# A change to a kernel

A Trainium2 kernel in Tile for eight cores. Each change is traced through the code before it is run; then its result is given, and at the end why.

## The inputs

From the reference program:

~~~python
kernel_name = 'mk_recurrent_d1_jaxref_r4_aa4fe6'
_drawn_inputs = setup_float32
def setup_float32(seed: int=0):
    np.random.seed(seed)
    _w = jnp.asarray
    def _L0_attn_setup():
        import jax, jax.numpy as jnp
        import numpy as np
        D_MODEL = 512
        N_HEADS = 16
        SEQ_LEN = 512
        BATCH = 2
        BIAS_MAX = 8.0
        def alibi_bias(n_heads, seq_len, dtype):
            pos = jnp.arange(1 - seq_len, 1, dtype=dtype)
            m = jnp.arange(1, n_heads + 1, dtype=dtype) * (BIAS_MAX / n_heads)
            slopes = 1.0 / 2.0 ** m
            return pos[None, :] * slopes[:, None]
        key = jax.random.key(0)
        k1, k2, k3 = jax.random.split(key, 3)
        s = 1.0 / np.sqrt(D_MODEL)
        x = jax.random.normal(k1, (BATCH, SEQ_LEN, D_MODEL), dtype=jnp.float32)
        Wqkv = jax.random.normal(k2, (3 * D_MODEL, D_MODEL), dtype=jnp.float32) * s
        b_qkv = jnp.zeros((3 * D_MODEL,), dtype=jnp.float32)
        Wout = jax.random.normal(k3, (D_MODEL, D_MODEL), dtype=jnp.float32) * s
        b_out = jnp.zeros((D_MODEL,), dtype=jnp.float32)
        return {'x': x, 'Wqkv': Wqkv, 'b_qkv': b_qkv, 'Wout': Wout, 'b_out': b_out}
    _L0_attn_in = _L0_attn_setup()
    def _L0_ffn_setup():
        import jax, jax.numpy as jnp
        import numpy as np
        DIM = 512
        HIDDEN = 2048
        NUM_EXPERTS = 2
        BATCH, SEQ = (4, 256)
        key = jax.random.key(0)
        k1, k2, k3, k4 = jax.random.split(key, 4)
        x = jax.random.normal(k1, (BATCH, SEQ, DIM), dtype=jnp.float32)
        w_router = jax.random.normal(k2, (NUM_EXPERTS, DIM), dtype=jnp.float32) * (1.0 / np.sqrt(DIM))
        w_fc = jax.random.normal(k3, (NUM_EXPERTS, HIDDEN, DIM), dtype=jnp.float32) * (1.0 / np.sqrt(DIM))
        w_proj = jax.random.normal(k4, (NUM_EXPERTS, DIM, HIDDEN), dtype=jnp.float32) * (1.0 / np.sqrt(HIDDEN))
        return {'x': x, 'w_router': w_router, 'w_fc': w_fc, 'w_proj': w_proj}
    _L0_ffn_in = _L0_ffn_setup()
    _d = {'L0_attn_x': _L0_attn_in['x'], 'L0_attn_Wqkv': _L0_attn_in['Wqkv'], 'L0_attn_b_qkv': _L0_attn_in['b_qkv'], 'L0_attn_Wout': _L0_attn_in['Wout'], 'L0_attn_b_out': _L0_attn_in['b_out'], 'L0_ffn_w_router': _L0_ffn_in['w_router'], 'L0_ffn_w_fc': _L0_ffn_in['w_fc'], 'L0_ffn_w_proj': _L0_ffn_in['w_proj']}
    _x0 = _d['L0_attn_x']
    _d['L0_attn_x'] = jax.random.normal(jax.random.fold_in(jax.random.key(0), 1), (8, 512, 512), dtype=_x0.dtype)
    del _x0
    return _d
def setup_float32(seed=0):
    import zlib
    import numpy as np
    out = dict(_drawn_inputs(seed))
    spreads = {'L0_attn_b_qkv': (0.0, 0.1), 'L0_attn_b_out': (0.0, 0.1)}
    factors = {}
    for name, (base, spread) in spreads.items():
        noise = np.random.default_rng([zlib.crc32(name.encode()), seed]).standard_normal(out[name].shape)
        drawn = base * np.exp(spread * noise) if base else spread * noise
        out[name] = jnp.asarray(drawn.astype(out[name].dtype))
    for name, factor in factors.items():
        out[name] = (out[name] * factor).astype(out[name].dtype)
    return out
def setup_inputs():
    return {k: jnp.asarray(v).astype(jnp.bfloat16) for k, v in setup_float32(0).items()}
~~~

## The kernel

This version passes the check below.

~~~python
import numpy as np
import concourse.bass as bass
from concourse import mybir
from concourse.kernels.custom_comms.operand import get_peer_info
from concourse.libnrt import PhysicalAddress
from concourse.replica_groups import logical_to_physical_core_id
BF = mybir.dt.bfloat16
F32 = mybir.dt.float32
F16 = mybir.dt.float16
I32 = mybir.dt.int32
ACT = mybir.ActivationFunctionType
ALU = mybir.AluOpType
AX = mybir.AxisListType
ET = mybir.EngineType
H = 16
NS = 576
def input_shard_spec():
    return {"L0_attn_x": (("core_a", "core_b", "hbm"), None, None)}
def _qwidth(h):
    return 128 if h < 2 else 256 if h < 4 else 512
def _exp_pieces():
    cols, table = {}, []
    for h in range(H):
        slope = 2.0 ** (-(h + 1) * 0.5)
        R = _qwidth(h)
        for kt in range(4):
            for a in range(0, 512, R):
                if a + R <= 128 * kt:
                    continue
                cols[h, kt, a] = len(table)
                k = 128 * kt + np.arange(128)
                table.append(slope * (k - (a + R / 2)))
    return cols, np.stack(table, 1).astype(np.float32)
EXP = {0: 0, 1: 0, 3: 1, 4: 1}
SLOT = {0: 0, 1: 128, 3: 320, 4: 448}
TBLK = {0: [0, 4], 1: [0, 1, 3, 4], 2: [0, 1, 2, 3, 4], 3: [0, 1, 2, 3, 4]}
def kernel(tc, ins, outs):
    nc = tc.nc
    x, wqkv, bqkv = ins["L0_attn_x"], ins["L0_attn_Wqkv"], ins["L0_attn_b_qkv"]
    wout, bout = ins["L0_attn_Wout"], ins["L0_attn_b_out"]
    wr, wfc, wproj = ins["L0_ffn_w_router"], ins["L0_ffn_w_fc"], ins["L0_ffn_w_proj"]
    out = outs[0]
    V, S, G, PE = nc.vector, nc.scalar, nc.gpsimd, nc.tensor
    ecols, etab = _exp_pieces()
    NE = etab.shape[1]
    p = np.arange(128)
    tok = p[:, None] + 128 * np.arange(4)[None, :]
    blk = np.stack([p, 128 + p, 256 + p % 64, 320 + p, 448 + p], 1)
    thr = np.tile(64.0 * np.arange(9)[None, :], (128, 1))
    slopes = np.tile((2.0 ** (-0.5 * np.arange(1, 17)))[None, :], (128, 1))
    f32c = np.concatenate([etab, 575.0 - tok, blk, thr, slopes, tok], 1).astype(np.float32)
    f16c = np.concatenate([np.eye(128), (p[:, None] < p[None, :])], 1).astype(np.float16)
    f32d = nc.inline_tensor(f32c, name="f32c")
    f16d = nc.inline_tensor(f16c, name="f16c")
    from contextlib import ExitStack
    with ExitStack() as st:
        cst = st.enter_context(tc.sbuf_pool(name="cst", bufs=1))
        wrk = st.enter_context(tc.sbuf_pool(name="wrk", bufs=2))
        psum = st.enter_context(tc.psum_pool(name="psum", bufs=1))
        def ps(tag, bufs, dtype=F32, shape=(128, 512)):
            return psum.tile(list(shape), dtype, name=tag, tag=tag, bufs=bufs)
        x_sb = cst.tile([128, 4, 512], BF, name="x_sb")
        for t in range(4):
            (nc.sync if t % 2 == 0 else S).dma_start(out=x_sb[:, t, :], in_=x[0, t * 128 : (t + 1) * 128, :])
        fc = cst.tile([128, f32c.shape[1]], F32, name="fc")
        hc = cst.tile([128, f16c.shape[1]], F16, name="hc")
        bqk = cst.tile([8, 128], BF, name="bqk")
        wr2 = cst.tile([2, 512], BF, name="wr2")
        brow = cst.tile([1, 1024], BF, name="brow")
        idb = cst.tile([128, 128], BF, name="idb")
        pm = cst.tile([2, 128], BF, name="pm")
        ones16 = cst.tile([128, 128], F16, name="ones16")
        onesb = cst.tile([128, 128], BF, name="onesb")
        zrow = cst.tile([128, 512], BF, name="zrow")
        sched = tc.manual_schedule(engines={ET.PE, ET.Pool, ET.SP})
        sched.__enter__()
        G.dma_start(out=wr2[:], in_=wr[:, :])
        G.dma_start(out=bqk[:], in_=bqkv[0:1024].rearrange("(t p) -> t p", p=128))
        G.memset(pm[:], 1.0)
        G.affine_select(out=pm[:], in_=pm[:], pattern=[[0, 128]], compare_op=ALU.is_ge, fill=-1.0, base=0, channel_multiplier=-1)
        G.memset(idb[:], 1.0)
        G.affine_select(out=idb[:], in_=idb[:], pattern=[[1, 128]], compare_op=ALU.is_equal, fill=0.0, base=0, channel_multiplier=-1)
        G.dma_start(out=brow[:, 0:512], in_=bqkv[1024:1536].unsqueeze(0))
        G.dma_start(out=hc[:], in_=f16d[:, :])
        G.dma_start(out=fc[:], in_=f32d[:, :])
        G.dma_start(out=brow[:, 512:1024], in_=bout[:].unsqueeze(0))
        G.memset(onesb[:], 1.0)
        G.memset(ones16[:], 1.0)
        G.memset(zrow[:], 0.0)
        keep = cst.tile([128, 1], F32, name="keep")
        G.memset(keep[:], 1.0)
        ebias = fc[:, 0:NE]
        c575 = fc[:, NE : NE + 4]
        cblk = fc[:, NE + 4 : NE + 9]
        cthr = fc[:, NE + 9 : NE + 18]
        cslope = fc[:, NE + 18 : NE + 34]
        cqpos = fc[:, NE + 34 : NE + 38]
        id16 = hc[:, 0:128]
        tri16 = hc[:, 128:256]
        epst = cst.tile([128, 1], F32, name="epst")
        V.memset(epst[:], 1e-5)
        warm = cst.tile([128, 512], BF, name="warm")
        V.memset(warm[:], 0.0)
        wact = cst.tile([128, 1], F32, name="wact")
        S.activation(out=wact[:], in_=epst[:], func=ACT.Sqrt)
        woT = cst.tile([128, 4, 512], BF, name="woT")
        wfT = cst.tile([128, 2 * 4 * 2048], BF, name="wfT")
        wpT = cst.tile([128, 2 * 16 * 512], BF, name="wpT")
        xs = cst.tile([128, 4, NS], BF, name="xs")
        qT_all = cst.tile([128, 2048], BF, name="qT")
        kT_all = cst.tile([128, 2048], BF, name="kT")
        qT = [qT_all[:, g * 512 : g * 512 + 512] for g in range(4)]
        kT = [kT_all[:, g * 512 : g * 512 + 512] for g in range(4)]
        v_sb = cst.tile([128, 4, 512], BF, name="v_sb")
        s_sb = cst.tile([128, 4, 512], BF, name="s_sb")
        ctxT_all = cst.tile([128, 2048], BF, name="ctxT")
        ctxT = [ctxT_all[:, g * 512 : g * 512 + 512] for g in range(4)]
        ppT = [cst.tile([128, 512], BF, name=f"ppT{b}") for b in range(5)]
        hw = cst.tile([128, 4], F32, name="hw")
        early = late = cst
        dpool = st.enter_context(tc.tile_pool(name="dram", bufs=1, space=bass.MemoryType.DRAM))
        xs_d = dpool.tile([NS, 512], BF, name="xs_d")
        r0 = cst.tile([128, 4096], BF, name="r0", tag="r0")
        r1 = cst.tile([128, 4096], BF, name="r1", tag="r1")
        wqT = [v.rearrange("p (k n) -> p k n", k=4) for v in (r0[:, 0:2048], r0[:, 2048:4096], r1[:, 0:2048])]
        xnTa = r1[:, 2048:4096].rearrange("p (k n) -> p k n", k=4)
        for i, a, b in ((0, 128, 256), (1, 128, 256), (2, 0, 512), (0, 256, 512), (1, 256, 512), (0, 0, 128), (1, 0, 128)):
            nc.sync.dma_start_transpose(out=wqT[i][:, :, a:b], in_=wqkv[i * 512 + a : i * 512 + b, :])
        wf4 = wfT[:].rearrange("p (e k n) -> p e k n", e=2, k=4)
        wp4 = wpT[:].rearrange("p (e j n) -> p e j n", e=2, j=16)
        def load_fc(e):
            for q in range(4):
                r = slice(q * 512, q * 512 + 512)
                nc.sync.dma_start_transpose(out=wf4[:, e, :, r], in_=wfc[e, r, :])
        def load_proj(e, qs=(0, 1, 2, 3)):
            for q in qs:
                r = slice(q * 512, q * 512 + 512)
                nc.sync.dma_start_transpose(out=wp4[:, e, q * 4 : q * 4 + 4, :], in_=wproj[e, :, r])
        load_fc(0)
        xn = early.tile([128, 4, 512], BF, name="xn")
        mv = early.tile([128, 4, 2], F32, name="mv")
        rstd = early.tile([128, 4], F32, name="rstd")
        for i in range(9):
            w = ps("av", 2)
            PE.matmul(w[:], lhsT=warm[:, 0:128], rhs=warm[:], start=True, stop=True)
        wdp = ps("s", 4)
        PE.matmul(wdp[:], lhsT=pm[:], rhs=wr2[:], start=True, stop=True)
        wd = wdp[:]
        bvb = cst.tile([128, 512], BF, name="bvb")
        bob = cst.tile([128, 512], BF, name="bob")
        bqkT = cst.tile([128, 8], F32, name="bqkT")
        def bn(t):
            st6 = wrk.tile([128, 6], F32, name="st6")
            V.bn_stats(out=st6[:], in_=x_sb[:, t, :])
            V.bn_aggr(out=mv[:, t, :], in_=st6[:])
            S.activation(out=rstd[:, t : t + 1], in_=mv[:, t, 1:2], func=ACT.Sqrt, bias=epst[:])
        tps = {}
        def norm(t):
            V.reciprocal(out=rstd[:, t : t + 1], in_=rstd[:, t : t + 1])
            V.tensor_scalar(
                out=xn[:, t, :], in0=x_sb[:, t, :], scalar1=mv[:, t, 0:1], scalar2=rstd[:, t : t + 1],
                op0=ALU.subtract, op1=ALU.mult,
            )
            tps[t] = tp = ps("hp", 2, BF)
            for k in range(4):
                PE.transpose(tp[:, k * 128 : (k + 1) * 128], xn[:, t, k * 128 : (k + 1) * 128], idb[:])
            for i in range(2):
                w = ps("av", 2)
                PE.matmul(w[:], lhsT=warm[:, 0:128], rhs=warm[:], start=True, stop=True)
        def tcopy(t):
            S.copy(out=xnTa[:, :, t * 128 : (t + 1) * 128], in_=tps[t][:].rearrange("p (k q) -> p k q", k=4))
        dl = early.tile([128, 4], F32, name="dl")
        e0 = early.tile([128, 4], F16, name="e0")
        ne0 = early.tile([128, 4], F32, name="ne0")
        sc = early.tile([128, 5], F32, name="sc")
        sci = early.tile([128, 5], I32, name="sci")
        eoi = cst.tile([128, 10], I32, name="eoi")
        sc16 = early.tile([128, 4], F16, name="sc16")
        dn = early.tile([128, 1], F32, name="dn")
        with tc.manual_schedule(engines={ET.DVE, ET.Activation}):
            bn(0)
            bn(1)
            norm(0)
            bn(2)
            tcopy(0)
            norm(1)
            bn(3)
            tcopy(1)
            norm(2)
            tcopy(2)
            norm(3)
            tcopy(3)
            for t in range(4):
                junk = wrk.tile([128, 512], F32, name="th")
                V.scalar_tensor_tensor(
                    out=junk[:], in0=x_sb[:, t, :], scalar=mv[:, t, 0:1], in1=wd[:], op0=ALU.subtract, op1=ALU.mult,
                    accum_out=dl[:, t : t + 1],
                )
            S.activation(out=wact[:], in_=rstd[:, 3:4], func=ACT.Exp)
            V.tensor_tensor(out=dl[:], in0=dl[:], in1=rstd[:], op=ALU.mult)
            V.tensor_scalar(out=e0[:], in0=dl[:], scalar1=0.0, scalar2=None, op0=ALU.is_ge)
            V.tensor_scalar(out=ne0[:], in0=dl[:], scalar1=0.0, scalar2=None, op0=ALU.is_lt)
            V.tensor_tensor(out=sc[:, 0:4], in0=ne0[:], in1=c575, op=ALU.mult)
        bps = ps("av", 2, BF)
        PE.transpose(bps[:, 0:8], bqk[:], idb[0:8, 0:8])
        V.tensor_copy(out=bqkT[:], in_=bps[:, 0:8])
        bb = ps("av", 2)
        PE.matmul(bb[:], lhsT=onesb[0:1, :], rhs=brow[:, 0:512], start=True, stop=True)
        S.copy(out=bvb[:], in_=bb[:])
        def val(t):
            a = ps("av", 2)
            for k in range(4):
                PE.matmul(a[:], lhsT=xnTa[:, k, t * 128 : (t + 1) * 128], rhs=wqT[2][:, k, :], start=k == 0, stop=k == 3)
            V.tensor_tensor(out=v_sb[:, t, :], in0=a[:], in1=bvb[:], op=ALU.add)
        def qk(g, parts=(0, 1)):
            for which in parts:
                dst = (qT, kT)[which]
                a = ps("hp", 2)
                o = g * 128
                for k in range(4):
                    PE.matmul(a[:], lhsT=wqT[which][:, k, o : o + 128], rhs=xnTa[:, k, :], start=k == 0, stop=k == 3)
                bc = bqkT[:, which * 4 + g : which * 4 + g + 1]
                V.tensor_scalar(out=dst[g], in0=a[:], scalar1=bc, scalar2=None, op0=ALU.add)
        def reload():
            with tc.If(emid == 1):
                nc.sync.dma_start(out=wfT[:, 0:8192], in_=wfT[:, 8192:16384])
                nc.sync.dma_start(out=wpT[:, 0:8192], in_=wpT[:, 8192:16384])
        scale = 32.0 ** -0.5
        fsum = cst.tile([128, 9], F32, name="fsum")
        pts = {}
        later = []
        def do_later(n):
            for f, c in later[:n]:
                f(c)
            del later[:n]
        pending = []
        def flush():
            while pending:
                pt = pending.pop()
                G.affine_select(
                    out=pt[:, :, 0:128], in_=pt[:, :, 0:128], pattern=[[0, 4], [1, 128]], compare_op=ALU.is_ge, fill=0.0,
                    base=0, channel_multiplier=-1,
                )
        def scores(g, kt):
            flush()
            q0 = 128 * kt
            pt = late.tile([128, 4, 512 - q0], BF, name=f"pt{kt}", bufs=2)
            sps = [ps("s", 4) for i in range(4)]
            for i in range(4):
                r = slice(32 * i, 32 * i + 32)
                PE.matmul(sps[i][:, q0:512], lhsT=kT[g][r, q0 : q0 + 128], rhs=qT[g][r, q0:512], start=True, stop=True)
            for i in range(4):
                h = 4 * g + i
                R = _qwidth(h)
                for a in range(0, 512, R):
                    lo, hi = max(a, q0), a + R
                    if hi <= lo:
                        continue
                    c = ecols[h, kt, a]
                    S.activation(
                        out=pt[:, i, lo - q0 : hi - q0], in_=sps[i][:, lo:hi], func=ACT.Exp, bias=ebias[:, c : c + 1], scale=scale
                    )
            pending.append(pt)
            pts[g, kt] = pt
        def av(g):
            flush()
            cp = ps("av", 2)
            dp = ps("av", 2)
            for kt in range(4):
                for i in range(4):
                    r = slice(32 * i, 32 * i + 32)
                    PE.matmul(dp[r, 128 * kt : 512], lhsT=onesb[:, 0:32], rhs=pts[g, kt][:, i, :], start=kt == 0, stop=kt == 3, tile_position=(0, 32 * i))
            for kt in range(4):
                for i in range(4):
                    h = 4 * g + i
                    r = slice(32 * i, 32 * i + 32)
                    PE.matmul(cp[r, 128 * kt : 512], lhsT=v_sb[:, kt, h * 32 : h * 32 + 32], rhs=pts[g, kt][:, i, :], start=kt == 0, stop=kt == 3, tile_position=(0, 32 * i))
            dsb = wrk.tile([128, 512], F32, name="dsb")
            csb = wrk.tile([128, 512], F32, name="csb")
            S.activation(out=dsb[:], in_=dp[:], func=ACT.Copy, accum_out=fsum[:, g : g + 1])
            S.copy(out=csb[:], in_=cp[:])
            def piece(c):
                r = slice(c * 128, c * 128 + 128)
                V.reciprocal(out=dsb[:, r], in_=dsb[:, r])
                G.tensor_tensor(out=ctxT[g][:, r], in0=csb[:, r], in1=dsb[:, r], op=ALU.mult)
            def total(c):
                junk = wrk.tile([128, 512], F32, name="csb")
                S.activation(out=junk[:], in_=dsb[:], func=ACT.Copy, accum_out=fsum[:, 4 + g : 5 + g])
            later.extend((piece, c) for c in range(4))
            later.append((total, 0))
        def exact_attention():
            iok = wrk.tile([128, 512], F32, name="th")
            G.iota(iok[:], pattern=[[1, 512]], base=0, channel_multiplier=0, allow_small_or_imprecise_dtypes=True)
            with tc.For_i(0, 4, 1) as g:
                kst = wrk.tile([128, 512], BF, name="lr", tag="lr")
                V.tensor_copy(out=kst[:], in_=kT_all[:, bass.ds(g * 512, 512)])
                vst = wrk.tile([128, 4, 128], BF, name="lm", tag="lm")
                V.tensor_copy(out=vst[:], in_=v_sb[:, :, bass.ds(g * 128, 128)])
                slp = wrk.tile([128, 4], F32, name="slp")
                V.tensor_copy(out=slp[:], in_=cslope[:, bass.ds(g * 4, 4)])
                with tc.For_i(0, 4, 1) as qt:
                    qst = wrk.tile([128, 128], BF, name="qst")
                    V.tensor_copy(out=qst[:], in_=qT_all[:, bass.ds(g * 512 + qt * 128, 128)])
                    qp = wrk.tile([128, 1], F32, name="qp")
                    V.tensor_copy(out=qp[:], in_=cqpos[:, bass.ds(qt, 1)])
                    cp = ps("av", 2)
                    for i in range(4):
                        r = slice(32 * i, 32 * i + 32)
                        sp = ps("s", 4)
                        PE.matmul(sp[:], lhsT=qst[r, :], rhs=kst[r, :], start=True, stop=True)
                        bt = wrk.tile([128, 512], F32, name="dsb")
                        V.tensor_scalar(out=bt[:], in0=iok[:], scalar1=qp[:], scalar2=-1e30, op0=ALU.is_gt, op1=ALU.mult)
                        V.scalar_tensor_tensor(out=bt[:], in0=iok[:], scalar=slp[:, i : i + 1], in1=bt[:], op0=ALU.mult, op1=ALU.add)
                        V.scalar_tensor_tensor(out=bt[:], in0=sp[:], scalar=scale, in1=bt[:], op0=ALU.mult, op1=ALU.add)
                        nm = wrk.tile([128, 1], F32, name="nm")
                        V.tensor_reduce(out=nm[:], in_=bt[:], axis=AX.X, op=ALU.max)
                        V.tensor_scalar(out=nm[:], in0=nm[:], scalar1=-1.0, scalar2=None, op0=ALU.mult)
                        den = wrk.tile([128, 1], F32, name="den")
                        S.activation(out=bt[:], in_=bt[:], func=ACT.Exp, bias=nm[:], accum_out=den[:])
                        V.reciprocal(out=den[:], in_=den[:])
                        pn = wrk.tile([128, 512], BF, name="u")
                        V.tensor_scalar(out=pn[:], in0=bt[:], scalar1=den[:], scalar2=None, op0=ALU.mult)
                        tp = ps("hp", 2, BF)
                        for kt in range(4):
                            PE.transpose(tp[:, kt * 128 : kt * 128 + 128], pn[:, kt * 128 : kt * 128 + 128], idb[:])
                        pT = wrk.tile([128, 512], BF, name="pT")
                        S.copy(out=pT[:], in_=tp[:])
                        for kt in range(4):
                            PE.matmul(
                                cp[r, 0:128], lhsT=vst[:, kt, r], rhs=pT[:, kt * 128 : kt * 128 + 128],
                                start=kt == 0, stop=kt == 3, tile_position=(0, 32 * i),
                            )
                    V.tensor_copy(out=ctxT_all[:, bass.ds(g * 512 + qt * 128, 128)], in_=cp[:, 0:128])
        def outproj(t):
            a = ps("s", 4)
            for g in range(4):
                PE.matmul(a[:], lhsT=ctxT[g][:, t * 128 : (t + 1) * 128], rhs=woT[:, g, :], start=g == 0, stop=g == 3)
            V.tensor_tensor(out=s_sb[:, t, :], in0=a[:], in1=bob[:], op=ALU.add)
            V.tensor_scalar(out=s_sb[:, t, :], in0=s_sb[:, t, :], scalar1=hw[:, t : t + 1], scalar2=None, op0=ALU.mult)
        def slots():
            rp = ps("av", 2)
            for t in range(4):
                for tt in range(t + 1):
                    PE.matmul(
                        rp[:, t : t + 1], lhsT=tri16 if tt == t else ones16[:], rhs=e0[:, tt : tt + 1], start=tt == 0, stop=tt == t
                    )
            for tt in range(4):
                PE.matmul(rp[:, 4:5], lhsT=ones16[:], rhs=e0[:, tt : tt + 1], start=tt == 0, stop=tt == 3)
            V.tensor_tensor(out=sc[:, 0:4], in0=sc[:, 0:4], in1=rp[:, 0:4], op=ALU.add)
            V.tensor_tensor(out=sc[:, 4:5], in0=cblk[:, 0:1], in1=rp[:, 4:5], op=ALU.add)
            V.tensor_copy(out=sci[:], in_=sc[:])
            eo = early.tile([128, 9], F32, name="eo")
            V.tensor_scalar(out=eo[:], in0=cthr, scalar1=rp[:, 4:5], scalar2=8192.0, op0=ALU.is_ge, op1=ALU.mult)
            V.tensor_copy(out=eoi[:, 0:9], in_=eo[:])
            V.tensor_scalar(out=eoi[:, 9:10], in0=cthr[:, 4:5], scalar1=rp[:, 4:5], scalar2=None, op0=ALU.is_ge)
            V.tensor_scalar(out=dn[:], in0=rp[:, 4:5], scalar1=256.0, scalar2=None, op0=ALU.subtract)
            V.tensor_tensor(out=dn[:], in0=dn[:], in1=dn[:], op=ALU.mult)
            V.tensor_scalar(out=fsum[:, 8:9], in0=dn[:], scalar1=4096.5, scalar2=1e30, op0=ALU.is_gt, op1=ALU.mult)
            V.tensor_copy(out=sc16[:], in_=sc[:, 0:4])
            scat = []
            for t in range(5):
                scat.append(G.indirect_dma_start(
                    out=xs_d[:, :], out_offset=bass.IndirectOffsetOnAxis(ap=sci[0 : 128 if t < 4 else 64, t : t + 1], axis=0),
                    in_=xn[:, t, :] if t < 4 else zrow[0:64, :], in_offset=None,
                ))
            for i in range(5):
                for j in range(i):
                    tc.declare_no_dep(scat[i].ins, scat[j].ins, reason="every slot is written once")
        with tc.manual_schedule(engines={ET.DVE}):
            qk(1, (0,))
            slots()
            qk(1, (1,))
        val(0)
        scores(1, 0)
        val(1)
        val(2)
        scores(1, 1)
        qk(2)
        scores(1, 2)
        val(3)
        scores(1, 3)
        qk(3)
        scores(2, 0)
        qk(0)
        av(1)
        scores(2, 1)
        load_proj(0, (0,))
        nc.sync.dma_start_transpose(out=xs[:, :, :], in_=xs_d[:, :])
        load_proj(0, (1, 2, 3))
        load_fc(1)
        load_proj(1)
        nc.sync.dma_start_transpose(out=woT[:, :, :], in_=wout[:, :])
        emid = nc.values_load(
            eoi[0:1, 9:10], engines=[ET.SP], min_val=0, max_val=1, skip_runtime_bounds_check_because="a comparison result",
        )
        scb = early.tile([128, 4, 128], F16, name="scb")
        G.tensor_copy(out=scb[:], in_=sc16[:].unsqueeze(2).to_broadcast([128, 4, 128]))
        def unpermuter():
            ab = early.tile([128, 4], F32, name="ab")
            V.tensor_scalar(out=ab[:], in0=dl[:], scalar1=-1.0, scalar2=None, op0=ALU.mult)
            V.tensor_tensor(out=ab[:], in0=ab[:], in1=dl[:], op=ALU.min)
            S.activation(out=ab[:], in_=ab[:], func=ACT.Exp)
            V.tensor_scalar(out=ab[:], in0=ab[:], scalar1=2.0, scalar2=2.0, op0=ALU.mult, op1=ALU.add)
            V.reciprocal(out=hw[:], in_=ab[:])
            bb = ps("av", 2)
            PE.matmul(bb[:], lhsT=onesb[0:1, :], rhs=brow[:, 512:1024], start=True, stop=True)
            S.copy(out=bob[:], in_=bb[:])
            srp = ps("av", 2)
            for t in range(4):
                PE.matmul(srp[:, t * 128 : (t + 1) * 128], lhsT=scb[:, t, :], rhs=id16, start=True, stop=True)
            srow = early.tile([128, 512], F16, name="srow")
            V.tensor_copy(out=srow[:], in_=srp[:])
            for b in range(5):
                V.tensor_scalar(out=ppT[b][:], in0=srow[:], scalar1=cblk[:, b : b + 1], scalar2=None, op0=ALU.is_equal)
        big = cst
        recv = []
        for i in range(4):
            rt = cst.tile([128, 4096 if i < 2 else 3584], BF, name=f"r{i}", tag=f"r{i}")[:, 0:3584]
            recv.append(rt.rearrange("p (r d) -> p r d", r=7) if i < 2 else rt.rearrange("p (r t d) -> p r t d", r=7, t=2))
        ysb, asb, yps = {}, {}, {}
        y_all = late.tile([128, 5 * 512], BF, name="y_all")
        for b in range(5):
            ysb[b] = y_all[:, b * 512 : b * 512 + 512]
        def fcg(b, jg):
            if jg == 0:
                asb[b] = late.tile([128, 16, 128], BF, name="a_sb", bufs=2)
            hp = ps("hp", 2)
            for jj in range(4):
                j = jg * 4 + jj
                for k in range(4):
                    PE.matmul(
                        hp[:, jj * 128 : (jj + 1) * 128], lhsT=wf4[:, EXP[b], k, j * 128 : (j + 1) * 128],
                        rhs=xs[:, k, SLOT[b] : SLOT[b] + 128], start=k == 0, stop=k == 3,
                    )
            hv = hp[:].rearrange("p (j q) -> p j q", j=4)
            lr = wrk.tile([128, 4, 128], BF, name="lr")
            lm = wrk.tile([128, 4, 128], BF, name="lm")
            if b == 3 or jg % 2:
                S.activation(out=lr[:], in_=hv, func=ACT.Abs, scale=0.5)
            else:
                V.tensor_scalar(out=lr[:], in0=hv, scalar1=0.5, scalar2=None, op0=ALU.mult)
            V.tensor_tensor(out=lm[:], in0=hv, in1=lr[:], op=ALU.max)
            G.tensor_tensor(out=asb[b][:, jg * 4 : jg * 4 + 4, :], in0=lm[:], in1=lm[:], op=ALU.mult)
            do_later(1)
        def proj(b, j0, j1):
            if j0 == 0:
                yps[b] = ps("av", 2)
            yp = yps[b]
            do_later(2)
            for j in range(j0, j1):
                PE.matmul(yp[:], lhsT=asb[b][:, j, :], rhs=wp4[:, EXP[b], j, :], start=j == 0, stop=j == 15)
            if j1 == 16:
                if b == 3:
                    V.scalar_tensor_tensor(out=ysb[b][:], in0=yp[:], scalar=keep[:], in1=zrow[:], op0=ALU.mult, op1=ALU.add)
                else:
                    V.tensor_copy(out=ysb[b][:], in_=yp[:])
        def mid_fc(m):
            hp = ps("hp", 2)
            for k in range(4):
                for q in range(2):
                    PE.matmul(
                        hp[64 * q : 64 * q + 64, :], lhsT=xs[:, k, 256:320], rhs=wf4[:, 0, k, (2 * m + q) * 512 : (2 * m + q + 1) * 512],
                        start=k == 0, stop=k == 3, tile_position=(0, 64 * q),
                    )
            lr = wrk.tile([128, 512], BF, name="lr")
            lm = wrk.tile([128, 512], BF, name="lm")
            S.activation(out=lr[:], in_=hp[:], func=ACT.Abs, scale=0.5)
            V.tensor_tensor(out=lm[:], in0=hp[:], in1=lr[:], op=ALU.max)
            G.tensor_tensor(out=a2m[:, m, :], in0=lm[:], in1=lm[:], op=ALU.mult)
        def mid_turn():
            tp = ps("hp", 2, BF, (128, 1024))
            for m in range(2):
                for c in range(4):
                    o = (m * 4 + c) * 128
                    PE.transpose(tp[:, o : o + 128], a2m[:, m, c * 128 : c * 128 + 128], idb[:])
            S.copy(out=atm, in_=tp[:])
        a2m = xn[:, 0:2, :]
        atm = xn[:, 2:4, :].rearrange("p a b -> p (a b)")
        def mid_proj(c0, c1):
            yp = ps("av", 2)
            for n in range(8):
                m, c = divmod(n, 4)
                for q in range(2):
                    PE.matmul(
                        yp[64 * q : 64 * q + 64, 0 : c1 - c0], lhsT=atm[:, n * 128 + q * 64 : n * 128 + q * 64 + 64],
                        rhs=wp4[:, 0, (2 * m + q) * 4 + c, c0:c1], start=n == 0, stop=n == 7, tile_position=(0, 64 * q),
                    )
            if c0 == 256:
                S.copy(out=ysb[2][:, c0:c1], in_=yp[:, 0 : c1 - c0])
            else:
                V.tensor_copy(out=ysb[2][:, c0:c1], in_=yp[:, 0 : c1 - c0])
        def exact_experts():
            with tc.For_i(0, 16, 1) as j:
                for proj_w in (False, True):
                    wn = wrk.tile([128, 4, 128], BF, name="lm")
                    if proj_w:
                        src = wproj[0, :, bass.ds(j * 128, 128)].rearrange("(c p) n -> p c n", p=128)
                    else:
                        src = wfc[0, bass.ds(j * 128, 128), :].rearrange("p (c n) -> p c n", c=4)
                    nc.sync.dma_start(out=wn[:], in_=src)
                    tp = ps("hp", 2, BF)
                    for c in range(4):
                        PE.transpose(tp[:, c * 128 : c * 128 + 128], wn[:, c, :], idb[:])
                    if proj_w:
                        S.copy(out=wpT[:, bass.ds(j * 512, 512)], in_=tp[:])
                    else:
                        S.copy(out=wf4[:, 0, :, bass.ds(j * 128, 128)], in_=tp[:].rearrange("p (c n) -> p c n", c=4))
            with tc.For_i(0, 2, 1) as u, tc.For_i(0, 2, 1) as v:
                ycs = bass.ds(u * 1536 + v * 512, 512)
                V.memset(y_all[:, ycs], 0.0)
                for w in range(2):
                    eh = wrk.tile([128, 1], I32, name="eh")
                    V.tensor_copy(out=eh[:], in_=eoi[:, bass.ds(u * 5 + v * 2 + w, 1)])
                    eo = nc.values_load(
                        eh[0:1, 0:1], engines=[ET.PE], min_val=0, max_val=8192,
                        skip_runtime_bounds_check_because="a comparison result times 8192",
                    )
                    xh = wrk.tile([128, 4, 64], BF, name="u")
                    V.tensor_copy(out=xh[:], in_=xs[:, :, bass.ds(u * 320 + v * 128 + w * 64, 64)])
                    a = late.tile([128, 16, 128], BF, name="a_sb", bufs=2)
                    G.memset(a[:], 0.0)
                    with tc.For_i(0, 16, 1) as j:
                        hp = ps("hp", 2)
                        hv = hp[:, 0:64]
                        for k in range(4):
                            PE.matmul(hv, lhsT=wfT[:, bass.ds(eo + (j * 128 + k * 2048), 128)], rhs=xh[:, k, :], start=k == 0, stop=k == 3)
                        lr = wrk.tile([128, 64], BF, name="lr")
                        lm = wrk.tile([128, 64], BF, name="lm")
                        S.activation(out=lr[:], in_=hv, func=ACT.Abs, scale=0.5)
                        V.tensor_tensor(out=lm[:], in0=hv, in1=lr[:], op=ALU.max)
                        af = a[:].rearrange("p j q -> p (j q)")
                        G.tensor_tensor(out=af[:, bass.ds(j * 128 + w * 64, 64)], in0=lm[:], in1=lm[:], op=ALU.mult)
                    yf = ps("av", 2)
                    for j in range(16):
                        PE.matmul(yf[:], lhsT=a[:, j, :], rhs=wpT[:, bass.ds(eo + j * 512, 512)], start=j == 0, stop=j == 15)
                    V.tensor_tensor(out=y_all[:, ycs], in0=yf[:], in1=y_all[:, ycs], op=ALU.add)
            eo = nc.values_load(
                eoi[0:1, 4:5], engines=[ET.DVE], min_val=0, max_val=8192,
                skip_runtime_bounds_check_because="a comparison result times 8192",
            )
            V.tensor_copy(out=wfT[:, 0:8192], in_=wfT[:, bass.ds(eo, 8192)])
            V.tensor_copy(out=wpT[:, 0:8192], in_=wpT[:, bass.ds(eo, 8192)])
            V.tensor_copy(out=zrow[:], in_=ysb[3])
            V.memset(keep[:], 0.0)
        ot = {}
        def gate(gp, t, c0, c1, o):
            n = c1 - c0
            th = wrk.tile([128, 512], F32, name="th")
            S.activation(out=th[:, 0:n], in_=gp[:, c0:c1], func=ACT.Tanh, scale=hw[:, t : t + 1])
            u = wrk.tile([128, 512], BF, name="u")
            V.scalar_tensor_tensor(out=u[:, 0:n], in0=th[:, 0:n], scalar=1.0, in1=gp[:, c0:c1], op0=ALU.add, op1=ALU.mult)
            V.tensor_tensor(out=u[:, 0:n], in0=u[:, 0:n], in1=s_sb[:, t, c0:c1], op=ALU.mult)
            V.tensor_tensor(out=o, in0=u[:, 0:n], in1=x_sb[:, t, c0:c1], op=ALU.add)
        def unperm(gp, t, blocks, first, last, c0=0, c1=512):
            for n, b in enumerate(blocks):
                PE.matmul(
                    gp[:, c0:c1], lhsT=ppT[b][:, t * 128 : (t + 1) * 128], rhs=ysb[b][:, c0:c1],
                    start=first and n == 0, stop=last and n == len(blocks) - 1,
                )
        def combine(t):
            gp = ps("s", 4)
            unperm(gp, t, TBLK[t], True, True)
            ot[t] = late.tile([128, 512], BF, name=f"o{t}")
            gate(gp, t, 0, 512, ot[t][:])
        dsched = tc.manual_schedule(engines={ET.DVE})
        dsched.__enter__()
        fcg(0, 0)
        scores(2, 2)
        fcg(0, 1)
        scores(2, 3)
        fcg(0, 2)
        scores(3, 0)
        av(2)
        fcg(0, 3)
        scores(3, 1)
        proj(0, 0, 8)
        scores(3, 2)
        proj(0, 8, 16)
        scores(3, 3)
        fcg(1, 0)
        scores(0, 0)
        av(3)
        fcg(1, 1)
        scores(0, 1)
        fcg(1, 2)
        scores(0, 2)
        fcg(1, 3)
        scores(0, 3)
        proj(1, 0, 8)
        flush()
        proj(1, 8, 16)
        reload()
        fcg(4, 0)
        av(0)
        fcg(4, 1)
        unpermuter()
        pid = nc.sync.partition_id()
        with tc.collective(replica_groups=[list(range(8))], shared_outs=recv, sems=4) as cc:
            def send(i):
                for arm in tc.SwitchCoreId([ET.Pool], n=128):
                    rank = arm.logical % 8
                    base = arm.logical - rank
                    if rank == 0:
                        total = 0
                        for r in range(1, 8):
                            src = PhysicalAddress.from_phys(logical_to_physical_core_id(base + r, arm.node_id_4), node_id=arm.node_id_4)
                            total += bin(get_peer_info(src, arm.pa).peer_dma_mask).count("1")
                        cc.wait_entry_barrier(synchronizes=[recv[i]])
                        cc.wait_inc(cc.sems[i], total, acquire=[recv[i]])
                    else:
                        dst = PhysicalAddress.from_phys(logical_to_physical_core_id(base, arm.node_id_4), node_id=arm.node_id_4)
                        pi = get_peer_info(arm.pa, dst)
                        cc.remote_dma(
                            recv[i][:, rank - 1], ot[i][:], remote_sem=cc.sems[i], pid=pi.peer_pid,
                            routing_id=pi.peer_routing_id, dma_engine_mask=pi.peer_dma_mask,
                        )
            def store(i):
                with tc.If(pid == 0):
                    if i < 2:
                        ts = slice(i * 128, (i + 1) * 128)
                        nc.sync.dma_start(out=out[0, ts, :], in_=ot[i][:])
                        nc.sync.dma_start(out=out[1:8, ts, :].rearrange("r p d -> p r d"), in_=recv[i])
                    else:
                        cs = slice(256 * (i - 2), 256 * (i - 1))
                        nc.sync.dma_start(out=out[0, 256:512, cs].rearrange("(t p) d -> p t d", p=128), in_=ot[i][:])
                        for t in (2, 3):
                            nc.sync.dma_start(out=out[1:8, t * 128 : t * 128 + 128, cs].rearrange("r p d -> p r d"), in_=recv[i][:, :, t - 2, :])
            fcg(4, 2)
            fcg(4, 3)
            proj(4, 0, 8)
            do_later(len(later))
            fok = cst.tile([128, 9], F32, name="fok")
            fcnt = cst.tile([128, 1], F32, name="fcnt")
            V.tensor_scalar(out=fok[:], in0=fsum[:], scalar1=1e25, scalar2=0.0, op0=ALU.is_lt, op1=ALU.add, accum_out=fcnt[:])
            fc16 = cst.tile([128, 2], F16, name="fc16")
            V.tensor_copy(out=fc16[:, 0:1], in_=fcnt[:])
            V.tensor_tensor(out=fc16[:, 1:2], in0=fcnt[:], in1=fok[:, 8:9], op=ALU.subtract)
            fp = ps("s", 4)
            PE.matmul(fp[:, 0:2], lhsT=ones16[:], rhs=fc16[:], start=True, stop=True)
            flag = cst.tile([128, 2], I32, name="flag")
            V.tensor_copy(out=flag[:], in_=fp[:, 0:2])
            proj(4, 8, 16)
            good = nc.values_load(
                flag[0:1, 0:1], min_val=0, max_val=1152, skip_runtime_bounds_check_because="a count of at most 1152",
            )
            with tc.If(good < 1152):
                exact_experts()
                sane = nc.values_load(
                    flag[0:1, 1:2], min_val=0, max_val=1024, skip_runtime_bounds_check_because="a count of at most 1024",
                )
                with tc.If(sane < 1024):
                    exact_attention()
            outproj(0)
            outproj(1)
            combine(0)
            fcg(3, 0)
            outproj(2)
            send(0)
            fcg(3, 1)
            outproj(3)
            store(0)
            fcg(3, 2)
            fcg(3, 3)
            mid_fc(0)
            mid_fc(1)
            proj(3, 0, 8)
            mid_turn()
            proj(3, 8, 16)
            combine(1)
            send(1)
            gp = {(t, c0): ps("s", 4) for c0 in (0, 256) for t in (2, 3)}
            for c0 in (0, 256):
                for t in (2, 3):
                    unperm(gp[t, c0], t, (0, 1, 4, 3), True, False, c0, c0 + 256)
            store(1)
            for i, c0, c1 in ((2, 0, 256), (3, 256, 512)):
                ot[i] = late.tile([128, 2, 256], BF, name=f"o{i}")
            def last(i, c0, c1):
                u = wrk.tile([128, 2, 256], BF, name="u")
                for t in (2, 3):
                    unperm(gp[t, c0], t, (2,), False, True, c0, c1)
                ths = []
                for t in (2, 3):
                    th = wrk.tile([128, 256], F32, name="th")
                    S.activation(out=th[:], in_=gp[t, c0][:, c0:c1], func=ACT.Tanh, scale=hw[:, t : t + 1])
                    ths.append(th)
                for t in (2, 3):
                    V.scalar_tensor_tensor(
                        out=u[:, t - 2, :], in0=ths[t - 2][:], scalar=1.0, in1=gp[t, c0][:, c0:c1], op0=ALU.add, op1=ALU.mult
                    )
                V.tensor_tensor(out=u[:], in0=u[:], in1=s_sb[:, 2:4, c0:c1], op=ALU.mult)
                V.tensor_tensor(out=ot[i][:], in0=u[:], in1=x_sb[:, 2:4, c0:c1], op=ALU.add)
            mid_proj(0, 256)
            mid_proj(256, 512)
            last(2, 0, 256)
            send(2)
            last(3, 256, 512)
            send(3)
            store(2)
            store(3)
        dsched.__exit__(None, None, None)
        sched.__exit__(None, None, None)
~~~

## The check

Each version is built for the chip and then run in the instruction-level simulator with its race detector on. The run must end, and the outputs must be finite and agree with the reference within bounds. A version can fail by a data race, a semaphore race, a deadlock, NaN or inf, wrong values, a read of memory that it has not written, or a refusal by the build. The simulator fills memory that was never written with NaN and refuses most reads of bytes that still belong to an earlier tile. Tile gives a tile its slot at its first write; tiles of one tag take their slots in the order in which the code first writes them, while other ready work may be reordered; a deadlock over slots is found when the kernel is built.

## Change 1, to the kernel above

~~~diff
--- before.py
+++ after.py
@@ -435,7 +435,7 @@
             hv = hp[:].rearrange("p (j q) -> p j q", j=4)
             lr = wrk.tile([128, 4, 128], BF, name="lr")
             lm = wrk.tile([128, 4, 128], BF, name="lm")
-            if b == 3 or jg % 2:
+            if b in (3, 4) or jg % 2:
                 S.activation(out=lr[:], in_=hv, func=ACT.Abs, scale=0.5)
             else:
                 V.tensor_scalar(out=lr[:], in0=hv, scalar1=0.5, scalar2=None, op0=ALU.mult)
@@ -570,17 +570,18 @@
         scores(2, 3)
         fcg(0, 2)
         scores(3, 0)
-        av(2)
         fcg(0, 3)
         scores(3, 1)
+        av(2)
         proj(0, 0, 8)
         scores(3, 2)
         proj(0, 8, 16)
         scores(3, 3)
+        unpermuter()
         fcg(1, 0)
         scores(0, 0)
+        fcg(1, 1)
         av(3)
-        fcg(1, 1)
         scores(0, 1)
         fcg(1, 2)
         scores(0, 2)
@@ -591,9 +592,8 @@
         proj(1, 8, 16)
         reload()
         fcg(4, 0)
+        fcg(4, 1)
         av(0)
-        fcg(4, 1)
-        unpermuter()
         pid = nc.sync.partition_id()
         with tc.collective(replica_groups=[list(range(8))], shared_outs=recv, sems=4) as cc:
             def send(i):
@@ -627,7 +627,10 @@
                             nc.sync.dma_start(out=out[1:8, t * 128 : t * 128 + 128, cs].rearrange("r p d -> p r d"), in_=recv[i][:, :, t - 2, :])
             fcg(4, 2)
             fcg(4, 3)
-            proj(4, 0, 8)
+            proj(4, 0, 16)
+            fcg(3, 0)
+            fcg(3, 1)
+            fcg(3, 2)
             do_later(len(later))
             fok = cst.tile([128, 9], F32, name="fok")
             fcnt = cst.tile([128, 1], F32, name="fcnt")
@@ -639,7 +642,7 @@
             PE.matmul(fp[:, 0:2], lhsT=ones16[:], rhs=fc16[:], start=True, stop=True)
             flag = cst.tile([128, 2], I32, name="flag")
             V.tensor_copy(out=flag[:], in_=fp[:, 0:2])
-            proj(4, 8, 16)
+            fcg(3, 3)
             good = nc.values_load(
                 flag[0:1, 0:1], min_val=0, max_val=1152, skip_runtime_bounds_check_because="a count of at most 1152",
             )
@@ -653,14 +656,10 @@
             outproj(0)
             outproj(1)
             combine(0)
-            fcg(3, 0)
             outproj(2)
             send(0)
-            fcg(3, 1)
             outproj(3)
             store(0)
-            fcg(3, 2)
-            fcg(3, 3)
             mid_fc(0)
             mid_fc(1)
             proj(3, 0, 8)
~~~

### Trace

1. The hunks, in order.
 - `fcg`: block 4 makes `lr` by `S.activation` Abs in place of DVE's 0.5 multiply; PSUM tag hp, tag lr.
 - `av(2)` moves after `fcg(0, 3)` and `scores(3, 1)`; tags av, dsb, csb, pt0 to pt3.
 - `unpermuter()` moves up to before `fcg(1, 0)`; tag av, hw, bob, ppT.
 - `av(3)` moves after `fcg(1, 1)`, and `av(0)` after `fcg(4, 1)`.
 - `proj(4, 0, 16)` replaces two halves; `fcg(3, 0..3)` moves before the `tc.If(good < 1152)`; tags a_sb, hp.

2. Abs. The old value is max(h, 0.5h); the new one is max(h, |0.5h|). For h = -2 these are -1 and 1, and `G.tensor_tensor(... lm, lm, mult)` gives 1 either way. For h ≥ 0 both give h. ACT may read PSUM, and `lr` is a bf16 SBUF output. The values match.

3. Are two pt slots per kt enough? The order per tag is g = 1, 2, 3, 0. `scores(3, 0)` needs the slot of g = 1, whose reader `av(1)` is earlier on PE. `scores(3, 1)` also needs only g = 1's slot, so it may precede `av(2)`. `scores(0, 0)` needs g = 2, read by `av(2)`, now before `proj(0, 0, 8)`. `scores(0, 1)` comes after `av(3)`. No allocation waits for a later reader.
 `av(2)` calls `flush()`, which masks (3,1); (2,3) was masked at `scores(3, 0)`.

4. The `later` queue. `av(1)` adds p0..p3 and total1; `fcg(0,0..3)` runs four pieces. `av(2)` leaves [total1, p0..p3, total2]. `proj(0,0,8)` takes total1 and p0; `proj(0,8,16)` takes p1 and p2; `fcg(1,0)` takes p3; `fcg(1,1)` takes total2, so the list is empty at `av(3)`.
 Then p0, p1 go at `fcg(1,2)` and `fcg(1,3)`, p2, p3 at `proj(1,0,8)`, and total3 at `proj(1,8,16)`. `av(0)` adds five: p0 and p1 at `fcg(4,2)` and `fcg(4,3)`, p2 and p3 at `proj(4,0,16)`, total0 at `fcg(3,0)`.
 All fsum columns are therefore written before `fok`, and ctxT before `outproj(0)`. The one call of `do_later(2)` for block 4 loses nothing.

5. dsb and csb have two slots. The csb order is g1, g2, junk1, junk2, g3, junk3, g0, junk0. junk1 takes g1's slot after its four pieces; junk2 comes after p3 at `fcg(1,0)`. dsb of g3 needs total1 done, and dsb of g0 needs total2 done; both were emitted earlier. No cycle.

6. PSUM av has two banks. `av(2)` now starts with no projection open, and its ACT copies drain both. `unpermuter` takes bb and srp after `proj(0, 8, 16)` drained; `proj(4, 0, 16)` opens and closes in one call. Nothing remains held.

7. `unpermuter` inputs: dl, brow, cblk and id16 are early; scb is written by `G.tensor_copy(out=scb[:], ...)` before `fcg(0, 0)` in Pool order. Its outputs hw, bob and ppT are first used in `outproj` and `combine`. Tile's dependencies order these.

8. `fcg(3)` early: weights are expert 1, as for `fcg(4)`, from `load_fc(1)`; xs columns 320 to 447 come from the full transpose. `reload()` only reads the upper halves. `exact_experts` rewrites `wf4[:, 0, ...]` and the lower wpT, and leaves xs and the upper halves alone. `proj(3)` still follows it, so `keep` and `zrow` still replace the result when the branch ran.

9. Does a_sb deadlock in the branch? Slots: asb[0] → A, asb[1] → B, asb[4] → A, asb[3] → B. asb[3] now lives across the If, until `proj(3, 8, 16)`. `exact_experts` makes `a` twice per body, with `G.memset(a[:], 0.0)`. For w = 0, A is free, since `proj(4, 0, 16)` is before the If. For w = 1, a fixed rotation would demand B, whose release is after the branch: a cycle. But slots come from a pool of free ones, so w = 1 can take A after w = 0's 16 `PE.matmul(yf[:], ...)` reads; DVE, PE and Pool all reach that point in code order. Trips (u,v) = (0,0) through (1,1) repeat this. It costs overlap, with no cycle under free-pool allocation.

10. Queues near the collective: `fcg(3)`'s Pool squares now precede `send(0)`, so rank 0's waits delay fewer of them. Sends, stores and semaphore totals are unchanged; `combine(0)` needs blocks 0 and 4, both projected by then. hp is filled and drained per `fcg`, and `flag` uses tag s with none held.

11. The riskiest new access is asb[3] held across a branch that allocates two more a_sb tiles; the line that closes it is the last read of the first `a`, `PE.matmul(yf[:], lhsT=a[:, j, :], ...)`, which frees a slot inside the body. The remaining doubt is a slot deadlock at build. The forecast is a pass.

Verdict before the run: it passes the check (chance of passing: 69 in 100).

### Result

The version deadlocked.

~~~text
concourse.bass_interp.DeadlockException: Deadlock detected!
Tile a_sb_1386 (needed by I-1325, BassTileConditionalBlock from kernel.py::649) is waiting for a slot of tag 'a_sb' (without tag= or offset=, a tile's tag is its name) of pool 'cst' (bufs=2); only 1 of that tag's slots is held (by a_sb_1217), but this control-flow block can't start until as many are free as its body uses.
If the tiles on a line above must be live at the same time, raise bufs= for their tag or give some of them another tag.
Core 0, ins I-1631, InstMatmult from kernel.py::337 deadlocked waiting for instruction I-1629, InstTensorCopy from kernel.py::333 to complete in instruction I-1631
Core 0, ins I-1631, InstMatmult from kernel.py::337 deadlocked waiting for instruction I-1605, InstMatmult from kernel.py::310 to start in instruction I-1631
Core 0, ins I-1631, InstMatmult from kernel.py::337 deadlocked waiting for instruction I-1325, BassTileConditionalBlock from kernel.py::649 to start in instruction I-1631
Core 0, ins I-1632, InstMatmult from kernel.py::337 deadlocked waiting for instruction I-1629, InstTensorCopy from kernel.py::333 to complete in instruction I-1632
Core 0, ins I-1632, InstMatmult from kernel.py::337 deadlocked waiting for instruction I-1605, InstMatmult from kernel.py::310 to start in instruction I-1632
Core 0, ins I-1632, InstMatmult from kernel.py::337 deadlocked waiting for instruction I-1631, InstMatmult from kernel.py::337 to start in instruction I-1632
Core 0, ins I-1633, InstMatmult from kernel.py::337 deadlocked waiting for instruction I-1632, InstMatmult from kernel.py::337 to start in instruction I-1633
Core 0, ins I-1634, InstMatmult from kernel.py::337 deadlocked waiting for instruction I-1629, In
~~~

## Trying a fix

The message says that the conditional block at line 649, `tc.If(good < 1152)`, waits for slots of tag `a_sb` with `bufs=2`. One slot is held, by `a_sb_1217`, and the block cannot start until as many are free as its body uses. `exact_experts` makes `a` once for each of two `w` values, so it asks for two. Moving `fcg(3, 0)` to `fcg(3, 3)` before the If makes `asb[3]` live across it, and its last reader, `proj(3, 8, 16)`, comes after. Step 9 counted on reuse within the body, but both slots must be free at entry. Lines 337, 333 and 310 (`outproj`, `exact_attention`) only wait behind the block; the list is cut. A repair must let the body manage with one slot. Sharing one `a` over both `w` keeps the early `fcg(3)` and adds no SBUF.

~~~diff
--- before.py
+++ after.py
@@ -509,4 +509,5 @@
                 ycs = bass.ds(u * 1536 + v * 512, 512)
                 V.memset(y_all[:, ycs], 0.0)
+                a = late.tile([128, 16, 128], BF, name="a_sb", bufs=2)
                 for w in range(2):
                     eh = wrk.tile([128, 1], I32, name="eh")
@@ -518,5 +519,4 @@
                     xh = wrk.tile([128, 4, 64], BF, name="u")
                     V.tensor_copy(out=xh[:], in_=xs[:, :, bass.ds(u * 320 + v * 128 + w * 64, 64)])
-                    a = late.tile([128, 16, 128], BF, name="a_sb", bufs=2)
                     G.memset(a[:], 0.0)
                     with tc.For_i(0, 16, 1) as j:
~~~

The body now uses one `a_sb` slot, and `proj(4, 0, 16)` frees one before the If while `asb[3]` keeps the other. The memset stays inside the `w` loop, so the other half is zero each time; for `w = 1` it waits for the matmuls of `w = 0`, earlier on PE. SBUF use is unchanged. The hp, av, s, lr and lm tiles are drained before the branch. What remains is a second fault behind the deadlock, in the reordered schedule. Chance of passing: 86 in 100.

The patched version passed the check.

The run confirms that the branch can start with one free `a_sb` slot; the patched version was not run on a chip. The patch cures the fault for the check and keeps every line of the change. Inside the branch the `w = 1` memset now waits for the `w = 0` projection, which reads the same `a`; the `w = 1` squares came after that projection in any case, since they read matmuls that PE runs after it. The text above the patch says that a repair must let the body manage with one slot, but the message names two others: a larger `bufs=` for the tag, or another tag for some of the tiles. It also says that lines 337, 333 and 310 "only wait behind the block"; 333 and 310 are inside it, in `exact_attention`.

## Why change 1 failed

The deciding rule is in the message: a conditional block "can't start until as many are free as its body uses". An `If` is scheduled as one discrete unit, so all the slots that the tiles made in its body use must be free at entry. The body used both `a_sb` slots, and that its second `a` could have reused the slot of the first did not let it start on one. The count goes no higher than the tag's slots: `exact_experts` makes more than two `hp` tiles on a tag with two slots, and the version before the change passes. Before the change every `fcg(3, …)` came after the branch and `proj(4, 8, 16)` drained `asb[4]` ahead of it, so both slots were free.

On a chip. The build stops while the instructions are being ordered, so no program exists and nothing reaches a chip.

The trace in hindsight. Step 9 found the right place and the right holder, then closed it wrongly: "slots come from a pool of free ones, so w = 1 can take A after w = 0's 16" matmuls. It assumed that reuse inside the branch would let the branch start with one slot free. Counting the two `a_sb` tiles that the body made against `bufs=2`, with `asb[3]` live across the `If`, would have shown the shortage before the run. The patched version makes one such tile per body, and that one fits. Step 11 repeats the mistake when it takes the last read of the first `a` as the line that closes the risk.

Step 10 is also wrong to count `cc.wait_inc` among the waits that delay the Pool squares: as called, it only declares a count and holds no engine, and later accesses of `recv[i]` on that core wait for it. Steps 1 and 2 should say that only block 4's even `jg` changes, since odd ones already used Abs.

To carry over. When a change moves a tile's first write ahead of a conditional block while its last read stays behind it, count the slots of that tag the block's body uses, all at once, against those still free at the block's start.
